# A change to a kernel

A Trainium2 kernel in raw Bass. Each change is traced through the code before it is run; then its result is given, and at the end why.

## The inputs

From the reference program:

~~~python
kernel_name = 'mk_gnn_resnorm_d2_gnn_r32_e14e48'
~~~

The reference program's inputs, by name, type and shape:

~~~text
x: float32 [3125, 64]
src: int32 [100000]
dst: int32 [100000]
edge_attr_3: float32 [100000, 3]
edge_weight1: float32 [100000, 1]
L0_gnn_Wi: float32 [128, 64]
L0_gnn_bi: float32 [128]
L0_gnn_Wq: float32 [4, 128, 128]
L0_gnn_bq: float32 [4, 128]
L0_gnn_Wk: float32 [4, 128, 128]
L0_gnn_bk: float32 [4, 128]
L0_gnn_Wv: float32 [4, 128, 128]
L0_gnn_bv: float32 [4, 128]
L0_gnn_Ws: float32 [4, 128, 128]
L0_gnn_bs: float32 [4, 128]
L0_gnn_Wbeta: float32 [4, 1, 384]
L0_gnn_ln_g: float32 [4, 128]
L0_gnn_ln_b: float32 [4, 128]
L0_gnn_W1: float32 [4, 512, 128]
L0_gnn_b1: float32 [4, 512]
L0_gnn_W2: float32 [4, 128, 512]
L0_gnn_b2: float32 [4, 128]
L0_gnn_Wo: float32 [64, 128]
L0_gnn_bo: float32 [64]
L1_gnn_mw1: float32 [144, 128]
L1_gnn_mb1: float32 [128]
L1_gnn_mw2: float32 [128, 64]
L1_gnn_mb2: float32 [64]
L1_gnn_uw1: float32 [128, 64]
L1_gnn_ub1: float32 [64]
L1_gnn_uw2: float32 [64, 64]
L1_gnn_ub2: float32 [64]
L1_gnn_ln_g: float32 [64]
L1_gnn_ln_b: float32 [64]
~~~

## The kernel

This version passes the check below. Parts that the changes do not touch are left out, as marked.

~~~python
from contextlib import ExitStack
import numpy as np
import concourse.bass as bass
from concourse import mybir
F32 = mybir.dt.float32
BF16 = mybir.dt.bfloat16
I32 = mybir.dt.int32
ALU = mybir.AluOpType
ACT = mybir.ActivationFunctionType
X = mybir.AxisListType.X
P = 128
N = 3125
E = 100000
L = 4
HEADS, DH = 8, 16
HID = HEADS * DH
NB = -(-N // P)
NPAD = NB * P
TILES = -(-E // P) + 2
PLACES = -(-E // P) + NB - 1
CH = 16
RING = 4
CHUNKS = -(-PLACES // CH)
V = CHUNKS * CH
VC = -(-V // P)
FULL, REM = CHUNKS // RING, CHUNKS % RING
G = 4
NG = CH // G
VW = DH + 1
KVW = HID + HEADS * VW
BW = 5
NI = NB // BW
NT = -(-NB // 4)
GW = BW * P
# ... lines 35 to 40 stand in the diff
STACK = P // NBASIS
QS, BAND = 2 * HID, KVW
VEC0_W = 3 * HID
VEC1 = {"bo": 0, "mb1": 64, "mb2": 192, "ub1": 256, "ub2": 320, "g": 384, "b": 448}
VEC1_W = 512
FIN_W = P + 64 + NB + 1
ASKED = ((0, 0), (1, 0), (0, 1), (2, 0), (1, 1), (3, 0), (2, 1), (3, 1), (4, 0), (4, 1))
PARTS = ((0, 3), (3, 6), (6, 9), (9, 12), (12, 14), (14, 16))
WITHIN = [m for m, (_, end) in enumerate(PARTS) if end % G]
assert NB % BW == 0 and REM > 1 and FULL % ROUNDS == 0
def build_program(nc, a, out):
    with ExitStack() as ctx:
        def sb(name, shape, dt=F32):
            return ctx.enter_context(nc.sbuf_tensor(name, shape, dt))
        def sem(name):
            return ctx.enter_context(nc.semaphore(name))
        def sems(name, n):
            return [sem(f"{name}{k}") for k in range(n)]
        bank = [ctx.enter_context(nc.psum_tensor(f"bank{k}", [P, 512], F32)) for k in range(8)]
# ... lines 60 to 66 stand in the diff
        eps = sb("eps", [P, 1])
        count = bank[4][:, 3 * P:4 * P]
        iota = sb("iota", [P, P])
        place = sb("place", [P, VC])
        centers = sb("centers", [P, 1])
        miss = sb("miss", [P, 1])
        spread = sb("spread", [3 * NG, NG, P], BF16)
# ... lines 74 to 76 left out
        xT = h[0:64, :, :].rearrange("p b k -> p (b k)")
        xn = sb("xn", [P, NB, 64])
        qs = sb("qs", [P, NB, QS])
        acc = sb("acc", [P, NB, HEADS * VW])
        flat_acc = acc[:, :, :].rearrange("p b k -> p (b k)")
        hT = [flat_acc[:, i * GA:i * GA + GW] for i in range(NI)]
# ... lines 83 to 93 stand in the diff
        cols = sb("cols", [P, 7])
        b_i = sb("b_i", [P, 1])
        w_2 = sb("w_2", [P, 4, HID])
# ... lines 97 to 99 left out
        vec1 = sb("vec1", [P, VEC1_W])
        w_o = sb("w_o", [P, 64])
        m_1 = sb("m_1", [64, 2 * HID])
        u_1 = sb("u_1", [64, 64])
        u_2 = sb("u_2", [64, 64])
        slots = sb("slots", [P, RING, CH, KVW])
        flat_slots = slots[:, :, :, :].rearrange("p a c k -> p (a c k)")
# ... lines 107 to 110 left out
        rcol = sb("rcol", [P, 2])
# ... lines 112 to 121 left out
        gap = sb("gap", [1, HEADS])
        shift = sb("shift", [P, HEADS])
# ... lines 124 to 165 left out
        su_f = flat_slots[:, 0:TILES]
        su_i = flat_slots[:, TILES:2 * TILES].bitcast(I32)
        su_o = flat_slots[:, 2 * TILES:3 * TILES]
        row = flat_slots[:, 9000:9000 + 12 * (NB + 1)].rearrange("p (a b) -> p a b", a=12)
        rowi = flat_slots[:, 9400:9400 + 4 * (NB + 1)].bitcast(I32).rearrange("p (a b) -> p a b", a=4)
        vt = flat_slots[:, 9600:9600 + 4 * VC].rearrange("p (a b) -> p a b", a=4)
        vti = sb("vti", [P, VC], I32)
        flat_qs = qs[:, :, :].rearrange("p b k -> p (b k)")
# ... lines 174 to 180 stand in the diff
        r_prev = oh_f[:, 2700:2700 + VC * P].rearrange("p (c e) -> p c e", c=VC)
# ... lines 182 to 203 stand in the diff
        x_ps, x_out, src_ps, dst_ps, pair_q, pair_s = sem("x_ps"), sem("x_out"), sem("src_ps"), sem("dst_ps"), sem("pair_q"), sem("pair_s")
        r_ps = sem("r_ps")
        t_in, t_ps, t_out = sem("t_in"), sem("t_ps"), sem("t_out")
        ffn_ps, ffn_act = sem("ffn_ps"), sem("ffn_act")
        composed, composed_kept, flag_ready, flag_ps, flag_out = sem("composed"), sem("composed_kept"), sem("flag_ready"), sem("flag_ps"), sem("flag_out")
        mean_ready, mean_ps, mean_out = sem("mean_ready"), sem("mean_ps"), sem("mean_out")
        hid_ps, hid_act, y_ps, y_ev = sem("hid_ps"), sem("hid_act"), sem("y_ps"), sem("y_ev")
        var_ready, var_ans = sem("var_ready"), sem("var_ans")
        h_new, a_ps, a_ev, tab_out, post = sem("h_new"), sem("a_ps"), sem("a_ev"), sem("tab_out"), sem("post")
        act_req, act_ans = sem("act_req"), sem("act_ans")
        node_done, acc_zero = sem("node_done"), sem("acc_zero")
# ... lines 215 to 217 left out
        oh_far = sem("oh_far")
        oh_made, sq_spread, ohT_made, q_spread = sem("oh_made"), sem("sq_spread"), sem("ohT_made"), sem("q_spread")
        spread_used, alpha_done, alpha_turned = sem("spread_used"), sem("alpha_done"), sem("alpha_turned")
        rcol_done, fwd_one, bwd_one = sem("rcol_done"), sem("fwd_one"), sem("bwd_one")
        rows_turned, rows_copied, carry_set = sem("rows_turned"), sem("rows_copied"), sem("carry_set")
        carries_packed = sem("carries_packed")
        f_done, b_done, cols_turned, cols_copied = sem("f_done"), sem("b_done"), sem("cols_turned"), sem("cols_copied")
        gap_done, shift_done, shift_spread, scale_done = sem("gap_done"), sem("shift_done"), sem("shift_spread"), sem("scale_done")
        fwd_two, bwd_two, max_done, arg_done = sem("fwd_two"), sem("bwd_two"), sem("max_done"), sem("arg_done")
        ex_done, ex_turned, w_done = sem("ex_done"), sem("ex_turned"), sem("w_done")
        acc_scaled, acc_done, part_ps = sem("acc_scaled"), sem("acc_done"), sem("part_ps")
# ... lines 229 to 235 stand in the diff
                   mean_ps, mean_out, hid_ps, hid_act, y_ps, y_ev, var_ready, var_ans,
                   max_done, node_done, ohT_made, oh_far, oh_made, sq_spread, one_set,
                   out_ready, post, q_spread, rbf_done, rcol_done, rows_copied, rows_turned,
# ... lines 239 to 250 left out
        def bc(ap, n):
            return ap.unsqueeze(1).to_broadcast([ap.shape[0], n, ap.shape[1]])
        def bcl(ap, n):
            return ap.unsqueeze(len(ap.shape)).to_broadcast([*ap.shape, n])
        def loaded(c, engine):
            _, values = nc.values_load_multi_w_load_instructions(
                place_blk[0:1, bass.ds(c * CH, CH)], [engine], min_val=0, max_val=NB - 1,
                skip_runtime_bounds_check_because="setup takes the minimum of every place's block and NB - 1, and counts from 0")
            return values
        block = ctx.enter_context(nc.Block())
# ... lines 261 to 275 stand in the diff
                load_indices(k, c)
            def load_indices(k, c):
                load_sources(k, c)
                load_terms(k, c)
            def load_sources(k, c):
                sp.dma_start(idx[:, k, :], src_e[:, bass.ds(c * CH, CH)]).then_inc(idx_in[k], 16)
            def load_terms(k, c):
                sp.dma_start(terms[:, k, :], flat_rel[:, bass.ds(c * CH * P, CH * P)].rearrange("f (j x) -> f j x", j=NG))\
                    .then_inc(terms_in[k], 16)
            def load_queries(l):
                sp.dma_start(w_qs[:, :], a["w_qs"][bass.ds(l * P, P), :]).then_inc(ld_q, 16)
                sp.dma_start(vec_qs[:, :], a["vec_qs"][bass.ds(l, 1), :].to_broadcast([P, QS])).then_inc(ld_q, 16)
            def load_keys(l):
                sp.dma_start(w_kv[:, :], a["w_kv"][bass.ds(l * P, P), :]).then_inc(ld_kv, 16)
                sp.dma_start(vec_kv[:, :], a["vec_kv"][bass.ds(l, 1), :].to_broadcast([P, KVW])).then_inc(ld_kv, 16)
            def load_layer(l):
                sp.wait_ge(h_new, START + 2 * NI * l)
                sp.dma_start(vec0[:, :], a["vec0"][bass.ds(l, 1), :].to_broadcast([P, VEC0_W])).then_inc(ld_layer, 16)
                sp.dma_start(cols[:, :], a["cols"][bass.ds(l * P, P), :]).then_inc(ld_layer, 16)
                sp.dma_start(w_1[:, :], a["w_1"][bass.ds(l * P, P), :]).then_inc(ld_layer, 16)
                sp.dma_start(w_2[:, :, :].rearrange("p a b -> p (a b)"), a["w_2"][bass.ds(l * P, P), :]).then_inc(ld_layer, 16)
            def store_table(l):
                for i in range(NI):
                    sp.wait_ge(a_ev, START + NB * l + BW * (i + 1))
                    sp.dma_start(kv_table[i * GW:(i + 1) * GW, :].rearrange("(b p) k -> p b k", p=P),
                                 kvst[:, i * BW:(i + 1) * BW, :]).then_inc(tab_out, 16)
            def stage_first(l):
                sp.wait_ge(spread_used, START + NG * CHUNKS * l)
                for k in range(RING):
                    load_indices(k, k)
            def stage_layer(l):
                with sp.Fori(1, FULL) as i:
                    for k in range(RING):
                        stage_indices(k, l, i)
                for k in range(REM):
# ... lines 311 to 316 stand in the diff
            sp.dma_start(flat_len.rearrange("(c p e) -> p c e", p=P, e=P), rows_l.bitcast(F32)).then_inc(su_len, 16)
            sp.wait_ge(su_taken, VC)
            for k in range(RING):
                load_sources(k, k)
            sp.wait_ge(su_flat, 1)
            sp.dma_start(flat_dst[1:1 + VC * P * P].rearrange("(c p e) -> p c e", p=P, e=P), r_dst).then_inc(su_dstd, 16)
            for at_end in (0, 1 + VC * P * P):
                sp.dma_start(flat_dst[at_end:at_end + 1].rearrange("(a b) -> a b", a=1), edge_word[:, 0:1]).then_inc(su_dstd, 16)
            sp.wait_ge(su_dstd, 48)
            for first, neighbour in ((0, r_prev), (2, r_next)):
                sp.dma_start(neighbour, flat_dst[first:first + VC * P * P].rearrange("(c p e) -> p c e", p=P, e=P)).then_inc(su_prev, 16)
# ... lines 328 to 333 left out
            sp.wait_ge(su_rst, 1)
            for i in range(2):
                for m in range(HEADS):
# ... lines 337 to 346 stand in the diff
                sp.wait_ge(a_ev, START + NB * (l + 1))
                load_keys(l + 1)
                sp.wait_ge(q_ev, START + NB * (l + 1))
# ... lines 350 to 357 left out
            for i in range(NI):
                sp.wait_ge(pair_s, START + 2 * (i + 1))
                sp.wait_ge(dst_ps, START + i + 1)
# ... lines 361 to 377 left out
        def _(pool):
            for s in counted:
                pool.sem_inc(s, START)
            pool.wait_ge(su_idx, 1)
            for c in range(VC):
                pool.indirect_dma_start(row_sets[:, c, :], None, a["edge_t"],
                                        bass.IndirectOffsetOnAxis(ap=vti[:, c:c + 1], axis=0)).then_inc(su_rows, 16)
            uses = [[pool.alloc_register(f"uses{k}_{j}") for j in range(NG)] for k in range(RING)]
            for k in range(RING):
                for j in range(NG):
# ... lines 388 to 399 stand in the diff
                    if isinstance(turn, int):
                        pool.wait_ge(slot_free[k][j], START + turn)
                    else:
                        pool.wait_ge(slot_free[k][j], START + used[j])
                        pool.reg_add(uses[k][j], uses[k][j], 1)
                    for t in range(j * G, min((j + 1) * G, places)):
                        pool.indirect_dma_start(slots[:, k, t, 0:width], None, table,
                                                bass.IndirectOffsetOnAxis(ap=idx[:, k, t:t + 1], axis=0))\
# ... lines 408 to 421 left out
        def _(act):
            def turned_onehots(g, j):
                act.wait_ge(sq_spread, START + NG * g + j + 1)
                act.wait_ge(q_spread, START + NG * g + max(j - 1, 0))
                act.activation(ohT[:, j % 2, :, :].rearrange("p a b -> p (a b)"), bank[j % 2][:, :], ACT.Relu,
                               bias=miss[:, 0:1], scale=-1.0).then_inc(ohT_made, 1)
            def onehots(l, g, k, prior):
                act.wait_ge(acc_done, START + CH * (l * CHUNKS + prior))
                for half in range(2):
# ... lines 431 to 434 left out
                    act.wait_ge(oh_far, START + CH * (l * (CHUNKS - 1) + prior) + (half + 1) * CH // 2)
                    act.activation(tiles, tiles, ACT.Relu, bias=1.0, scale=-1.0).then_inc(oh_made, 1)
            def attend_step(l, i, k, ahead):
# ... lines 438 to 454 left out
                act.wait_ge(acc_scaled, START + g)
# ... lines 456 to 463 left out
            def load_lengths(c, k):
                act.wait_ge(q_spread, START + NG * (L * CHUNKS + c - 1))
                act.dma_start(rbf[:, k % 2, :, :],
                              flat_len[bass.ds(c * CH * P, CH * P)].rearrange("(q je) -> q je", q=STACK).unsqueeze(1)
                              .to_broadcast([STACK, NBASIS, CH // STACK * P])).then_inc(len_in[k % 2], 16)
            def distances(nth, c, k):
                act.wait_ge(len_in[k % 2], 16 * nth)
                act.activation(rbf[:, k % 2, :, :], rbf[:, k % 2, :, :], ACT.Square, bias=centers[:, 0:1]).then_inc(sq_done, 1)
# ... lines 472 to 489 left out
                act.wait_ge(spread_used, START + NG * g + j + 1)
                s = slots[:, k, j * G:(j + 1) * G, HID:2 * HID]
                act.activation(s, s, ACT.Silu).then_inc(silu_done, 1)
# ... lines 493 to 499 stand in the diff
                                   bias=b_i[:, 0:1]).then_inc(in_act, 1)
            def keep_rows(l):
                for n in range(NT):
                    k = min(4, NB - 4 * n)
                    act.wait_ge(r_ps, START + NT * l + n + 1)
                    act.copy(h[:, 4 * n:4 * n + k, :], bank[n % 2][:, 0:k * P].rearrange("p (b k) -> p b k", b=k))\
                        .then_inc(h_ev, 1)
            def gate(l, i):
                act.wait_ge(act_req, START + NI * l + i + 1)
                act.activation(beta[:, i * BW:(i + 1) * BW], logit[:, 2, i * BW:(i + 1) * BW], ACT.Sigmoid).then_inc(act_ans, 1)
            def deviations(l, i):
                act.wait_ge(sums_ready, START + NI * l + i + 1)
                deviation(st[3], HID).then_inc(deviations_ready, 1)
            def x_deviations(i):
                act.wait_ge(x_sums, START + i + 1)
                deviation(x_dev, 64, st[1]).then_inc(x_devs, 1)
# ... lines 516 to 529 left out
            def turned_x(i):
                act.wait_ge(x_ps, START + i + 1)
                act.copy(xT[:, i * GW:i * GW + 4 * P], bank[0][0:64, :]).then_inc(x_out, 1)
                act.copy(xT[:, i * GW + 4 * P:(i + 1) * GW], bank[1][0:64, 0:P]).then_inc(x_out, 1)
            def sources(i):
                act.wait_ge(src_ps, START + i + 1)
                act.copy(kvst[:, i * BW:i * BW + 4, 0:HID], bank[0][:, :].rearrange("p (b k) -> p b k", b=4)).then_inc(pair_s, 1)
                act.copy(kvst[:, i * BW + 4, 0:HID], bank[1][:, 0:HID]).then_inc(pair_s, 1)
            def layer(l, last):
# ... lines 539 to 547 left out
                act.wait_ge(ld_layer, 64 * (l + 1))
# ... lines 549 to 569 left out
                if last:
                    for i in (NI - 2, NI - 1):
                        x_deviations(i)
# ... lines 573 to 578 stand in the diff
            load_lengths(0, 0)
            distances(1, 0, 0)
            basis(0, 0)
            turned_onehots(L * CHUNKS, 0)
            turned_onehots(L * CHUNKS, 1)
# ... lines 584 to 618 left out
        def _(pe):
            def spread_terms(g, turn, k, j):
                pe.wait_ge(terms_in[k], 16 * (turn + 1))
                pe.wait_ge(ohT_made, START + NG * g + max(j - 1, 0))
                pe.matmul(bank[j % 2][:, :], spread[:, j, :], terms[:, k, :], start=True, stop=True).then_inc(sq_spread, 1)
# ... lines 624 to 635 left out
            def add_up(g, k, j, width, done, base):
                pe.wait_ge(done, START + NG * base + j + 1)
                pe.wait_ge(oh_made, START + 2 * g + j // 2 + 1)
                for t in range(j * G, (j + 1) * G):
                    part = next(m for m in range(len(PARTS)) if PARTS[m][0] <= t < PARTS[m][1])
                    first, end = PARTS[part]
                    if t == first:
                        pe.wait_ge(acc_done, START + CH * g + (PARTS[part - 2][1] if part > 1 else PARTS[part - 2][1] - CH))
# ... lines 644 to 648 left out
                    elif t == end - 1:
                        mm.then_inc(part_ps, 1)
# ... lines 651 to 664 left out
            def attend_step(l, i, k, ahead):
# ... lines 666 to 687 left out
                pe.transpose(bank[4][:, P:2 * P], ex[:, :], ident[:, :]).then_inc(ex_turned, 1)
# ... lines 689 to 709 left out
            def message_step(i, k, ahead):
# ... lines 711 to 724 left out
                    spread_terms(n, turn_n, kn, 3)
                for j in (2, 3):
                    add_up(g, k, j, HID + 1, silu_done, c)
# ... lines 728 to 735 stand in the diff
                    pe.matmul(bank[2 + m % 2][:, 0:HALF], w_i[:, :], xT[:, m * HALF:(m + 1) * HALF],
                              start=True, stop=True).then_inc(in_ps, 1)
            def keys(l, i):
                pe.wait_ge(ld_kv, 32 * (l + 1))
                for b in range(BW):
                    m = BW * i + b
                    pe.wait_ge(a_ev, START + NB * l + max(m - 1, 0))
                    pe.matmul(bank[4 + m % 2 * 3][:, 0:BAND], hT[i][:, b * P:(b + 1) * P], w_kv[:, :], start=True, stop=True).then_inc(a_ps, 1)
            def queries(l):
                pe.wait_ge(ld_q, 32 * (l + 1))
                pe.wait_ge(a_ev, START + NB * (l + 1))
                for b in range(NB):
                    pe.wait_ge(q_ev, START + NB * l + max(b - 1, 0))
                    rows_b = hT[b // BW][:, b % BW * P:(b % BW + 1) * P]
                    pe.matmul(bank[6 + b % 2][:, 0:QS], rows_b, w_qs[:, :], start=True, stop=True).then_inc(s_ps, 1)
                    n = b // 4
                    if b % 4 == 0:
                        pe.wait_ge(h_ev, START + NT * l + max(n - 1, 0))
                    mm = pe.transpose(bank[n % 2][:, b % 4 * P:(b % 4 + 1) * P], rows_b, ident[:, :])
                    if b % 4 == 3 or b == NB - 1:
                        mm.then_inc(r_ps, 1)
            def turn_rows(l, i, last):
# ... lines 758 to 760 left out
                if last and i > 2:
                    pe.wait_ge(pair_s, START + 2 * (i - 2))
# ... lines 763 to 773 left out
            def contract(l, i, between=None):
                r = NI * l + i
                for s in range(2):
# ... lines 777 to 783 left out
                    mm.then_inc(f2_ps, 1)
            def outputs(i):
                pe.wait_ge(h_new, START + 2 * NI * (L - 1) + 2 * i + 2)
                pe.wait_ge(pair_q, START + 2 * max(i - 1, 0))
# ... lines 788 to 790 left out
                mm.then_inc(wo_ps, 1)
            def turn_x(i):
                pe.wait_ge(x_new, START + i + 1)
                pe.wait_ge(t_out, START + 2 * NI * (L - 1) + 2 * min(i + 3, NI))
                pe.wait_ge(pair_s, START + 2 * i)
                for b in range(BW):
                    mm = pe.transpose(bank[b // 4][0:64, (b % 4) * P:(b % 4 + 1) * P], xn[:, i * BW + b, :], ident[:, :])
                mm.then_inc(x_ps, 1)
            def pairs(i):
                pe.wait_ge(x_out, START + 2 * i + 2)
# ... lines 801 to 803 left out
                mm.then_inc(src_ps, 1)
                pe.wait_ge(pair_q, START + 2 * i)
                pe.wait_ge(wo_ev, START + min(i + 2, NI))
# ... lines 807 to 809 left out
                mm.then_inc(dst_ps, 1)
# ... lines 811 to 820 left out
            def layer(l, last):
                queries(l)
                blocks = block_numbers(0)
                pe.wait_ge(h_ev, START + NT * (l + 1))
# ... lines 825 to 832 left out
                pe.wait_ge(ld_layer, 64 * (l + 1))
# ... lines 834 to 851 left out
            for c in range(VC):
                mm = pe.transpose(bank[5 if c < 4 else 0][0:1, c % 4 * P:(c % 4 + 1) * P], vt[:, 3, c:c + 1], ident[:, :])
            mm.then_inc(su_blk, 1)
            for i in range(NI):
                pe.wait_ge(in_act, START + 2 * i + 2)
                keys(0, i)
            for n, rows_x in enumerate([r_src, r_rel]):
                pe.wait_ge(su_turn, n + 1)
                for c in range(VC):
                    k = n * VC + c
                    if k >= 2:
                        pe.wait_ge(su_taken, k - 1)
# ... lines 864 to 869 stand in the diff
            blocks = block_numbers(0)
            pe.wait_ge(ld_basis, 32)
            pe.matmul(bank[5][:, 0:64], m_2T, u_1b, start=True, stop=True)
            pe.matmul(bank[5][0:NB, 64:P], mb2_rows, u_1b, start=True, stop=True).then_inc(composed, 1)
            pe.wait_ge(rbf_done, START + 1)
            front(L * CHUNKS, turn_of(L, 0, 0), 0, blocks, 0)
# ... lines 876 to 903 left out
            pe.transpose(bank[4][0:NB, 0:P], logit[:, 1, :], ident[:, :]).then_inc(flag_ps, 1)
# ... lines 905 to 922 left out
        def _(dve):
# ... lines 924 to 932 left out
            dve.memset(all_ones, 1.0)
            dve.memset(eps[:, :], 1e-5)
            dve.memset(row[:, :, :], 0.0)
# ... lines 936 to 950 stand in the diff
            step(dve.tensor_scalar(row[:, 3, :], rp, float(P - 1), None, ALU.add))
            step(dve.tensor_copy(rowi[:, 0, :], row[:, 3, :]))
            step(dve.tensor_scalar(rowi[:, 1, :], rowi[:, 0, :], 7, None, ALU.arith_shift_right))
            step(dve.tensor_copy(row[:, 4, :], rowi[:, 1, :]))
            step(dve.tensor_tensor(row[:, 5, 0:NB], row[:, 4, 1:NB + 1], row[:, 2, 0:NB], ALU.subtract))
            step(dve.tensor_tensor_scan(row[:, 7, 0:NB], ones[:, 0:NB], row[:, 5, 0:NB], 0.0, op0=ALU.mult, op1=ALU.add))
            step(dve.tensor_tensor(row[:, 8, 0:NB], row[:, 7, 0:NB], row[:, 5, 0:NB], ALU.subtract))
# ... lines 958 to 964 stand in the diff
                    step(dve.scalar_tensor_tensor(out=row[:, 11, 0:NB], in0=row[:, 7, 0:NB], scalar=place[:, c:c + 1], in1=w,
                                                  op0=ALU.is_le, op1=ALU.mult, accum_out=vt[:, k, c:c + 1]))
            step(dve.tensor_tensor(vt[:, 2, :], vt[:, 1, :], place[:, :], ALU.add))
            step(dve.tensor_scalar(vt[:, 2, :], vt[:, 2, :], float(TILES - 1), None, ALU.min))
            step(dve.tensor_scalar(vt[:, 3, :], vt[:, 0, :], float(NB - 1), None, ALU.min))
            dve.tensor_copy(vti[:, :], vt[:, 2, :]).then_inc(su_idx, 1)
            step(dve.tensor_scalar(vt[:, 1, :], vt[:, 0, :], float(P), None, ALU.mult))
            def onehots(g, k, c, half):
                H = CH // 2
                dve.tensor_tensor(oh[:, k % 2, half * H:(half + 1) * H, :], bc(count[:, :], H),
                                  bcl(rel_e[:, bass.ds(c * CH + half * H, H)], P), ALU.is_equal).then_inc(oh_made, 1)
            def add_place(g, turn, k, t, blocks, width):
                part = next(m for m in range(len(PARTS)) if PARTS[m][0] <= t < PARTS[m][1])
                first, end = PARTS[part]
                if t == first and end % G == 0:
                    dve.wait_ge(slot_free[k][end // G - 1], START + turn + 1)
                elif t == first:
                    dve.wait_ge(part_ps, START + len(WITHIN) * g + WITHIN.index(part) + 1)
                dve.wait_ge(acc_done, START + CH * g + t)
                a_t, o = acc[:, blocks[t], 0:width], (t - first) * HEADS * VW
                dve.tensor_tensor(a_t, a_t, bank[6 + part % 2][:, o:o + width], ALU.add).then_inc(acc_done, 1)
# ... lines 986 to 990 left out
            def multiply(g, l, i, k, j):
# ... lines 992 to 994 left out
                dve.tensor_tensor(keys, keys, bank[2 + j % 2][:, :].rearrange("p (t k) -> p t k", t=G),
                                  ALU.mult).then_inc(spread_used, 1)
            def sum_heads(g, k, j):
                dve.wait_ge(spread_used, START + NG * g + j + 1)
                dve.tensor_reduce(alpha[:, :, j * G:(j + 1) * G].rearrange("p h t -> p t h"),
                                  slots[:, k, j * G:(j + 1) * G, 0:HID].rearrange("p t (h d) -> p t h d", h=HEADS),
# ... lines 1001 to 1007 stand in the diff
                dve.wait_ge(rcol_done, START + g + 1)
                dve.tensor_tensor_scan(bwd[:, ::-1], rst_b[:, c, :], aT[:, ::-1], -BIG, op0=ALU.add, op1=ALU.max)\
                    .then_inc(bwd_one, 1)
                dve.tensor_copy(f_in[:, 0, :, 0:1], f_out[:, :, CH:CH + 1]).then_inc(carry_set, 1)
            def carries(g, c):
# ... lines 1013 to 1016 left out
                dve.tensor_tensor_scan(f_out[:, :, :].rearrange("p h t -> p (h t)"),
                                       f_in[:, 1, :, :].rearrange("p h t -> p (h t)"),
                                       f_in[:, 0, :, :].rearrange("p h t -> p (h t)"), -BIG, op0=ALU.add, op1=ALU.max)\
                    .then_inc(f_done, 1)
                dve.wait_ge(rows_copied, START + 2 * g + 2)
                dve.tensor_tensor_scan(b_out[:, :, :].rearrange("p h t -> p (h t)")[:, ::-1],
                                       b_in[:, 1, :, :].rearrange("p h t -> p (h t)")[:, ::-1],
                                       b_in[:, 0, :, :].rearrange("p h t -> p (h t)")[:, ::-1], -BIG,
                                       op0=ALU.add, op1=ALU.max).then_inc(b_done, 1)
                dve.wait_ge(f_done, START + g + 1)
                dve.wait_ge(b_done, START + g + 1)
                dve.tensor_copy(c_row[:, :, :].rearrange("p a (h t) -> p a h t", h=HEADS), c_out).then_inc(carries_packed, 1)
# ... lines 1029 to 1035 stand in the diff
                turn = turn_of(l, i, k)
                g = l * CHUNKS + c
                n, kn, i_n = g + 1, (k + 1) % RING, i + (k + 1) // RING
                aT = bank[4][:, 0:P]
                R, Rb = rst[:, c, :], rst_b[:, c, :]
# ... lines 1041 to 1052 left out
                dve.wait_ge(acc_done, START + CH * g)
                a_0 = acc[:, blocks[0], :].rearrange("p (h k) -> p h k", h=HEADS)
                dve.tensor_tensor(a_0, a_0, bcl(scale[:, :], VW), ALU.mult).then_inc(acc_scaled, 1)
# ... lines 1056 to 1059 left out
                def weigh(j):
                    vals = slots[:, k, j * G:(j + 1) * G, HID:KVW].rearrange("p t (h k) -> p t h k", h=HEADS)
                    dve.tensor_tensor(vals, vals, bcl(exs[:, j * G:(j + 1) * G, :], VW), ALU.mult).then_inc(w_done, 1)
# ... lines 1063 to 1071 left out
                dve.wait_ge(acc_scaled, START + g + 1)
# ... lines 1073 to 1128 left out
            def projected_keys(l, i):
                dve.wait_ge(ld_kv, 32 * (l + 1))
# ... lines 1131 to 1162 left out
            def attended(l, i, step):
# ... lines 1164 to 1168 left out
                for b in range(BW):
                    ins = dve.scalar_tensor_tensor(out=spare[:, b, :], in0=o_c[i][:, b, :], scalar=1.0, in1=w02[:, :],
                                                   op0=ALU.mult, op1=ALU.mult,
                                                   accum_out=logit[:, 0, i * BW + b:i * BW + b + 1])
# ... lines 1173 to 1205 left out
            def new_x(i, step):
                y, z = t2[:, :, 0:64], t2[:, :, 64:128]
                dve.wait_ge(wo_ps, START + i + 1)
                dve.tensor_tensor(y, bank[4][:, 0:BW * 64].rearrange("p (b k) -> p b k", b=BW),
                                  bc(vec1[:, VEC1["bo"]:VEC1["bo"] + 64], BW), ALU.add).then_inc(wo_ev, 1)
                dve.wait_ge(wo_ev, START + i + 1)
# ... lines 1212 to 1216 left out
                dve.tensor_reduce(st[1][:, :], z, axis=X, op=ALU.add).then_inc(x_sums, 1)
                dve.wait_ge(x_devs, START + i + 1)
                step(dve.reciprocal(st[0][:, :], x_dev[:, :]))
                dve.tensor_tensor(xn[:, group(i), :], y, bcl(st[0][:, :], 64), ALU.mult).then_inc(x_new, 1)
                dve.wait_ge(x_new, START + i + 1)
            def destinations(i):
                bias = vec1[:, VEC1["mb1"]:VEC1["mb1"] + HID]
                dve.wait_ge(dst_ps, START + i + 1)
                dve.tensor_tensor(qs[:, i * BW:i * BW + 4, 0:HID], bank[7][:, :].rearrange("p (b k) -> p b k", b=4),
                                  bc(bias, 4), ALU.add).then_inc(pair_q, 1)
                dve.tensor_tensor(qs[:, i * BW + 4, 0:HID], bank[4][:, 0:HID], bias, ALU.add).then_inc(pair_q, 1)
            def finish_group(l, i, step, last):
# ... lines 1229 to 1231 left out
                dve.wait_ge(sums_ready, START + NI * l + min(i + 3, NI))
# ... lines 1233 to 1235 left out
            def layer(l, last):
# ... lines 1237 to 1245 left out
                dve.wait_ge(acc_done, START + CH * CHUNKS * (l + 1))
# ... lines 1247 to 1274 left out
            def take(k):
                dve.wait_ge(su_turned, k + 1)
                dst, c = (src_e, rel_e)[k // VC], k % VC
                dve.tensor_copy(dst[:, c * P:(c + 1) * P], bank[2 + k % 2][:, 0:P]).then_inc(su_taken, 1)
            for i in range(NI):
                projected_keys(0, i)
            dve.wait_ge(su_blk, 1)
            dve.tensor_copy(place_blk[:, 0:4 * P], bank[5][0:1, :])
            dve.tensor_copy(place_blk[:, 4 * P:V], bank[0][0:1, 0:V - 4 * P]).then_inc(su_blocks, 1)
            dve.wait_ge(su_rows, 16 * VC)
# ... lines 1285 to 1292 left out
            step(dve.tensor_scalar(r_ok, r_rel, 0.0, None, ALU.is_ge))
            step(dve.tensor_scalar(r_dst, r_rel, float(P), None, ALU.is_lt))
            step(dve.tensor_tensor(r_ok, r_ok, r_dst, ALU.mult))
            step(dve.scalar_tensor_tensor(out=r_dst, in0=rows_f, scalar=1.0, in1=r_ok, op0=ALU.add, op1=ALU.mult))
            dve.tensor_scalar(r_dst, r_dst, -1.0, None, ALU.add).then_inc(su_flat, 1)
            for k in range(VC, 2 * VC):
                take(k)
            step(dve.tensor_scalar(r_near, r_rel, -1.0, float(P), ALU.max, ALU.min))
# ... lines 1301 to 1323 stand in the diff
            P1 = K_LAYER * L + K_LAST
            v1 = lambda name, w=64: bc(vec1[:, VEC1[name]:VEC1[name] + w], BW)
            dve.wait_ge(tab_out, 16 * NI * (L + 1))
            dve.wait_ge(x_new, START + NI)
            dve.memset(slots[:, :, :, 2 * HID:2 * HID + 1], 1.0).then_inc(one_set, 1)
            dve.memset(acc[:, :, :], 0.0).then_inc(acc_zero, 1)
            dve.wait_ge(one_set, START + 1)
            dve.wait_ge(acc_zero, START + L + 1)
            onehots(L * CHUNKS, 0, 0, 0)
            onehots(L * CHUNKS, 0, 0, 1)
# ... lines 1334 to 1339 left out
            dve.tensor_tensor(flag_bias, bc(bank[5][0:NB, 64:P], NB), bcl(ident[0:NB, 0:NB], 64), ALU.mult).then_inc(composed_kept, 1)
            dve.tensor_tensor(xn[:, :, :], xn[:, :, :], bc(vec1[:, VEC1["b"]:VEC1["b"] + 64], NB), ALU.add).then_inc(one_set, 1)
# ... lines 1342 to 1346 left out
            dve.wait_ge(acc_done, START + CH * CHUNKS * (L + 1))
# ... lines 1348 to 1351 left out
            for i in range(NI):
                dve.tensor_tensor(mean[i], acc[:, group(i), 0:HID], bcl(beta[:, group(i)], HID), ALU.mult).then_inc(mean_ready, 1)
            def centered(i, m):
# ... lines 1355 to 1359 left out
                dve.tensor_reduce(var_of[n], sq, axis=X, op=ALU.add).then_inc(var_ready, 1)
# ... lines 1361 to 1375 left out
            def sent(i):
# ... lines 1377 to 1379 left out
                dve.tensor_tensor(out_rows[i], y_rows[i], bcl(inv_of[n], 64), ALU.mult).then_inc(out_ready, 1)
# ... lines 1381 to 1397 left out
def lay_out(inp):
# ... lines 1399 to 1433 left out
    a["iota"] = np.tile(np.arange(P, dtype=np.float32), (P, 1))
# ... lines 1435 to 1438 left out
    spread = z(3, NG, NG, P)
    for j in range(NG):
        spread[0, j, j], spread[1, j, j], spread[2, j, j] = 1.0, 1.0, -2.0 * n_p
    a["spread"] = spread.reshape(3 * NG, NG, P)
    a["centers"] = np.tile(-np.linspace(0.0, 10.0, NBASIS, dtype=np.float32), STACK)[:, None]
# ... lines 1444 to 1455 left out
~~~

## The check

Each version is built for the chip and then run in the instruction-level simulator with its race detector on. The run must end, and the outputs must be finite and agree with the reference within bounds. A version can fail by a data race, a semaphore race, a deadlock, NaN or inf, wrong values, a read of memory that it has not written, or a refusal by the build. The simulator fills memory that was never written with NaN and refuses most reads of bytes that still belong to an earlier tile.

## Change 1, to the kernel above

~~~diff
--- before.py
+++ after.py
@@ -35,6 +35,10 @@
 GA = BW * HEADS * VW
 HALF = GW // 2
 BIG = 1.0e30
+RW = P + 4
+SPAN = TILES
+HEAD = 512
+NEAR = RING
 ROUNDS = 4
 START = (RING - 1) * NG + 1
 NBASIS = 16
@@ -60,7 +64,7 @@
         kv_table = nc.dram_tensor("kv_table", [NPAD, KVW], F32, kind="Internal").ap()
         src_table = nc.dram_tensor("src_table", [NPAD, HID], F32, kind="Internal").ap()
         flat_dst = nc.dram_tensor("flat_dst", [VC * P * P + P], F32, kind="Internal").ap()
-        flat_rst = nc.dram_tensor("flat_rst", [2, CH, VC * HEADS, P], BF16, kind="Internal").ap()
+        flat_rst = nc.dram_tensor("flat_rst", [2, CH, VC * HEADS, RW], BF16, kind="Internal").ap()
         flat_len = nc.dram_tensor("flat_len", [VC * P * P], F32, kind="Internal").ap()
         flat_rel = nc.dram_tensor("flat_rel", [3, VC * P * P], BF16, kind="Internal").ap()
         ident = sb("ident", [P, P])
@@ -83,11 +87,10 @@
         src_e = sb("src_e", [P, VC * P], I32)
         rel_e = sb("rel_e", [P, VC * P])
         place_blk = sb("place_blk", [1, V], I32)
-        resets = sb("resets", [P, 2, CHUNKS, P], BF16)
-        rst = resets[:, 0, :, :]
-        rst_b = resets[:, 1, :, :]
-        rst_sum = sb("rst_sum", [P, CHUNKS, 2])
-        cont = sb("cont", [1, CHUNKS])
+        resets = sb("resets", [P, 2, CHUNKS, RW], BF16)
+        rst = resets[:, 0, :, 0:P]
+        rst_b = resets[:, 1, :, 0:P]
+        rst_ends = resets[:, :, :, :].bitcast(F32)[:, :, :, P // 2:RW // 2]
         w_qs = sb("w_qs", [P, QS])
         w_kv = sb("w_kv", [P, BAND])
         w_1 = sb("w_1", [P, 4 * HID])
@@ -174,7 +177,6 @@
         row_sets = flat_qs[:, 0:3 * VC * P].bitcast(I32).rearrange("p (c x) -> p c x", c=VC)
         rows_i, rows_d, rows_l = [row_sets[:, :, m * P:(m + 1) * P] for m in range(3)]
         rows_f = flat_qs[:, 3 * VC * P:4 * VC * P].rearrange("p (c e) -> p c e", c=VC)
-        rst_r = flat_slots[:, 13000:13000 + CHUNKS * P // 2].bitcast(BF16).rearrange("p (c e) -> p c e", c=CHUNKS)
         r_dst = oh_f[:, 0:VC * P].rearrange("p (c e) -> p c e", c=VC)
         r_rel = oh_f[:, 900:900 + VC * P].rearrange("p (c e) -> p c e", c=VC)
         r_ok = oh_f[:, 1800:1800 + VC * P].rearrange("p (c e) -> p c e", c=VC)
@@ -182,22 +184,27 @@
         all_ones = flat_slots[:, 10400:10400 + P]
         w_i = flat_slots[0:64, 10200:10200 + HID]
         r_next = r_ok
-        r_bf = flat_slots[:, 8200:8200 + VC * P].bitcast(BF16).rearrange("p (i c e) -> p i c e", i=2, c=VC)
+        r_words = flat_slots[:, 13000:13000 + VC * RW].rearrange("p (i c e) -> p i c e", i=2, c=VC)
+        r_bf = flat_slots[:, 13000:13000 + VC * RW].bitcast(BF16).rearrange("p (i c e) -> p i c e", i=2, c=VC)
+        below, chosen, diagonal = [flat_slots[:, 10530 + m * 30:10530 + m * 30 + NB + 1] for m in range(3)]
+        full_rows, tail_count, head_count, total = [flat_slots[0:NB + 1, 10620 + m:10621 + m] for m in range(4)]
+        limit_row, limit = flat_slots[:, 10630:10630 + NB + 1], flat_slots[:, 10660:10661]
+        first_dst = flat_slots[:, 10661:10662]
         r_src = flat_slots[:, 7300:7300 + VC * P].rearrange("p (c e) -> p c e", c=VC)
         spread_f = flat_slots[0:3 * NG, 12000:12000 + NG * P].rearrange("p (j e) -> p j e", j=NG)
         r_terms = flat_slots[:, 9800:9800 + 3 * VC * P // 2].bitcast(BF16).rearrange("p (f c e) -> p f c e", f=3, c=VC)
         r_near = flat_qs[:, 4 * VC * P:5 * VC * P].rearrange("p (c e) -> p c e", c=VC)
         r_sq = flat_qs[:, 5 * VC * P:6 * VC * P].rearrange("p (c e) -> p c e", c=VC)
         edge_word = flat_slots[0:1, 9700:9702]
-        ld_const, ld_w1, ld_layer, ld_dst = sem("ld_const"), sem("ld_w1"), sem("ld_layer"), sem("ld_dst")
+        ld_const, ld_count, ld_rows, ld_layer, ld_dst = sem("ld_const"), sem("ld_count"), sem("ld_rows"), sem("ld_layer"), sem("ld_dst")
         su_step, su_count, su_idx, su_rows = sem("su_step"), sem("su_count"), sem("su_idx"), sem("su_rows")
         su_flat, su_prev, su_rst, su_tabs = sem("su_flat"), sem("su_prev"), sem("su_rst"), sem("su_tabs")
         su_turn, su_turned, su_taken = sem("su_turn"), sem("su_turned"), sem("su_taken")
         su_len, su_rstd, su_dstd = sem("su_len"), sem("su_rstd"), sem("su_dstd")
-        su_blk, su_blocks, su_rev = sem("su_blk"), sem("su_blocks"), sem("su_rev")
+        su_blk, su_blocks = sem("su_blk"), sem("su_blocks")
         su_terms, su_termsd, terms_in = sem("su_terms"), sem("su_termsd"), sems("terms_in", RING)
         in_ps, in_act, s_ps, q_ev, h_ev = sem("in_ps"), sem("in_act"), sem("s_ps"), sem("q_ev"), sem("h_ev")
-        ld_q, ld_kv, f2_ps, weighed = sem("ld_q"), sem("ld_kv"), sem("f2_ps"), sem("weighed")
+        ld_q, ld_kv, f2_ps, su_far = sem("ld_q"), sem("ld_kv"), sem("f2_ps"), sem("su_far")
         wo_ps, wo_ev, x_new = sem("wo_ps"), sem("wo_ev"), sem("x_new")
         sums_ready, deviations_ready, x_sums, x_devs = sem("sums_ready"), sem("deviations_ready"), sem("x_sums"), sem("x_devs")
         x_dev = sb("x_dev", [P, BW])
@@ -229,7 +236,7 @@
         len_in, sq_done, rbf_done, ld_basis = sems("len_in", 2), sem("sq_done"), sem("rbf_done"), sem("ld_basis")
         silu_done, one_set = sem("silu_done"), sem("one_set")
         out_ready, out_sent = sem("out_ready"), sem("out_sent")
-        counted = [sums_ready, deviations_ready, x_sums, x_devs, in_ps, in_act, s_ps, q_ev, h_ev, f2_ps, weighed, wo_ps, wo_ev, x_new, x_ps, x_out, src_ps, dst_ps, r_ps, pair_q, pair_s, a_ev, a_ps, acc_done, part_ps, acc_scaled, acc_zero, act_ans, act_req,
+        counted = [sums_ready, deviations_ready, x_sums, x_devs, in_ps, in_act, s_ps, q_ev, h_ev, f2_ps, wo_ps, wo_ev, x_new, x_ps, x_out, src_ps, dst_ps, r_ps, pair_q, pair_s, a_ev, a_ps, acc_done, part_ps, acc_scaled, acc_zero, act_ans, act_req,
                    alpha_done, alpha_turned, arg_done, b_done, bwd_one, bwd_two, carries_packed,
                    carry_set, cols_copied, cols_turned, ex_done, ex_turned, f_done, ffn_act,
                    ffn_ps, fwd_one, fwd_two, gap_done, h_new, composed, composed_kept, flag_ready, flag_ps, flag_out, mean_ready,
@@ -261,15 +268,16 @@
         @block.sync
         def _(sp):
             sp.dma_start(su_i, a["dst_t"].rearrange("t e -> (t e)").rearrange("(p t) -> p t", p=P)).then_inc(ld_dst, 16)
-            for dst, name in ((ident[:, :], "ident"), (iota[:, :], "iota"), (place[:, :], "place"),
-                              (centers[:, :], "centers"), (w_i[:, :], "w_i"), (w_o[:, :], "w_o"),
-                              (m_1[:, :], "m_1"),
-                              (u_1[:, :], "u_1"), (u_2[:, :], "u_2"), (miss[:, :], "miss"), (spread_f, "spread")):
-                sp.dma_start(dst, a[name]).then_inc(ld_const, 16)
-            sp.dma_start(xT, a["xT"]).then_inc(ld_const, 16)
-            sp.dma_start(b_i[:, :], a["b_i"]).then_inc(ld_const, 16)
-            sp.dma_start(vec1[:, :], a["vec1"].to_broadcast([P, VEC1_W])).then_inc(ld_const, 16)
-            sp.dma_start(xn[:, :, :], a["x"].rearrange("(b p) k -> p b k", p=P)).then_inc(ld_const, 16)
+            for dst, name in ((iota[:, :], "iota"), (place[:, :], "place"), (ident[:, :], "ident")):
+                sp.dma_start(dst, a[name]).then_inc(ld_count, 16)
+            for dst, name in ((w_i[:, :], "w_i"), (b_i[:, :], "b_i"), (xT, "xT")):
+                sp.dma_start(dst, a[name]).then_inc(ld_rows, 16)
+            def load_rest():
+                for dst, name in ((centers[:, :], "centers"), (w_o[:, :], "w_o"), (m_1[:, :], "m_1"),
+                                  (u_1[:, :], "u_1"), (u_2[:, :], "u_2"), (miss[:, :], "miss"), (spread_f, "spread")):
+                    sp.dma_start(dst, a[name]).then_inc(ld_const, 16)
+                sp.dma_start(vec1[:, :], a["vec1"].to_broadcast([P, VEC1_W])).then_inc(ld_const, 16)
+                sp.dma_start(xn[:, :, :], a["x"].rearrange("(b p) k -> p b k", p=P)).then_inc(ld_const, 16)
             def stage_indices(k, l, i):
                 c = RING * i + k
                 sp.wait_ge(spread_used, START + NG * (l * CHUNKS + c - RING + 1))
@@ -311,6 +319,7 @@
                     stage_indices(k, l, FULL)
             load_keys(0)
             load_queries(0)
+            load_rest()
             load_layer(0)
             store_table(0)
             sp.wait_ge(su_rows, 16 * VC)
@@ -337,10 +346,12 @@
                     sp.dma_start(flat_rst[i].rearrange("t (c m) e -> m t c e", m=HEADS)[m], r_bf[m * CH:(m + 1) * CH, i, :, :])\
                         .then_inc(su_rstd, 16)
             sp.wait_ge(su_rstd, 16 * 2 * HEADS)
-            for i, turned_table in enumerate((rst, rst_r)):
-                sp.dma_start(turned_table.rearrange("p c e -> p (c e)"),
-                             flat_rst[i][:, 0:CHUNKS, :].rearrange("t c e -> t (c e)").unsqueeze(0).to_broadcast([HEADS, CH, CHUNKS * P]))\
-                    .then_inc(su_tabs, 16)
+            for first, end, landed_all in ((0, NEAR, su_tabs), (NEAR, CHUNKS, su_far)):
+                for i in range(2):
+                    sp.dma_start(resets[:, i, first:end, :].rearrange("p c e -> p (c e)"),
+                                 flat_rst[i][:, first:end, :].rearrange("t c e -> t (c e)").unsqueeze(0)
+                                 .to_broadcast([HEADS, CH, (end - first) * RW])).then_inc(landed_all, 16)
+            sp.wait_ge(su_far, 32)
             with sp.Fori(0, L - 1) as l:
                 stage_layer(l)
                 stage_first(l + 1)
@@ -388,12 +399,10 @@
                     pool.reg_mov(uses[k][j], 0)
             def gather_chunk(k, turn, l, table, width, places=CH):
                 used = [pool.snap(uses[k][j]) for j in range(NG)]
-                if k == 1:
-                    pool.wait_ge(su_rstd, 16 * 2 * HEADS)
                 if k == 2:
                     pool.wait_ge(su_termsd, 48)
                 if k == 3:
-                    pool.wait_ge(su_rev, 1)
+                    pool.wait_ge(su_rstd, 16 * 2 * HEADS)
                 pool.wait_ge(tab_out, 16 * NI * (l + 1))
                 pool.wait_ge(idx_in[k], 16 * (turn + 1))
                 for j in range(NG):
@@ -493,7 +502,7 @@
             def deviation(out, width, sums=st[5]):
                 return act.activation(out[:, :], sums[:, :], ACT.Sqrt, bias=eps[:, 0:1], scale=1.0 / width)
             def start_rows():
-                act.wait_ge(ld_const, 16 * 15)
+                act.wait_ge(ld_rows, 48)
                 for m in range(2 * NI):
                     act.wait_ge(in_ps, START + m + 1)
                     act.activation(hT[m // 2][:, m % 2 * HALF:(m % 2 + 1) * HALF], bank[2 + m % 2][:, 0:HALF], ACT.Gelu,
@@ -573,6 +582,7 @@
                         turned_x(i)
                         sources(i)
             start_rows()
+            act.wait_ge(ld_const, 16 * 9)
             with act.Fori(0, L - 1) as l:
                 layer(l, False)
             layer(L - 1, True)
@@ -728,8 +738,14 @@
                     if ahead:
                         rows(n, kn, j, blocks, c)
             pe.wait_ge(su_count, 1)
-            pe.matmul(bank[7][:, 0:NB + 1], all_ones, row[:, 0, :], start=True, stop=True).then_inc(su_count, 1)
-            pe.wait_ge(ld_const, 16 * 15)
+            pe.matmul(bank[7][:, 0:NB + 1], all_ones, below, start=True, stop=True)
+            pe.matmul(bank[7][0:NB + 1, 32:33], below, all_ones[:, 0:1], start=True, stop=True).then_inc(su_count, 1)
+            pe.wait_ge(su_count, 3)
+            pe.matmul(bank[5][0:NB + 1, 0:HEAD], chosen, su_f[:, 0:HEAD], start=True, stop=True)
+            pe.matmul(bank[6][0:NB + 1, 0:SPAN - HEAD], chosen, su_f[:, HEAD:SPAN], start=True, stop=True).then_inc(su_count, 1)
+            pe.wait_ge(su_count, 5)
+            pe.matmul(bank[7][:, 64:64 + NB + 1], all_ones[0:NB + 1, :], diagonal[0:NB + 1, :], start=True, stop=True).then_inc(su_count, 1)
+            pe.wait_ge(ld_rows, 48)
             def start_rows():
                 for m in range(2 * NI):
                     pe.wait_ge(in_act, START + max(m - 1, 0))
@@ -864,6 +880,7 @@
                     pe.transpose(bank[2 + k % 2][:, 0:P], rows_x[:, c, :], ident[:, :]).then_inc(su_turned, 1)
             pe.wait_ge(su_taken, 2 * VC)
             pe.wait_ge(su_blocks, 1)
+            pe.wait_ge(ld_const, 16 * 9)
             with pe.Fori(0, LAST) as l:
                 layer(l, False)
             layer(LAST, True)
@@ -936,15 +953,30 @@
             dve.memset(shift[:, :], 0.0)
             dve.memset(f_in[:, :, :, :], -BIG)
             dve.memset(b_in[:, :, :, :], -BIG)
+            dve.memset(vt[:, 0, :], 0.0)
             step(dve.memset(edge_word[:, :], -5.0))
+            dve.wait_ge(ld_count, 48)
+            dve.tensor_scalar(limit, place[:, 0:1], float(P), None, ALU.mult)
+            step(dve.tensor_scalar(limit_row, iota[:, 0:NB + 1], float(P), None, ALU.mult))
             dve.wait_ge(ld_dst, 16)
+            step(dve.tensor_copy(first_dst, su_i[:, 0:1]))
+            dve.tensor_scalar(below, limit_row, first_dst, None, ALU.is_gt).then_inc(su_count, 1)
             step(dve.tensor_copy(su_f, su_i))
-            for b in range(1, NB + 1):
-                step(dve.tensor_scalar(su_o, su_f, float(b * P), None, ALU.is_lt, ALU.add, accum_out=row[:, 0, b:b + 1]))
-            dve.memset(vt[:, 0, :], 0.0).then_inc(su_count, 1)
             dve.wait_ge(su_count, 2)
             rp = row[:, 1, :]
-            step(dve.tensor_copy(rp, bank[7][:, 0:NB + 1]))
+            dve.tensor_scalar(full_rows, bank[7][0:NB + 1, 32:33], -1.0, 0.0, ALU.add, ALU.max)
+            step(dve.tensor_scalar(row[:, 0, :], bank[7][:, 0:NB + 1], -1.0, 0.0, ALU.add, ALU.max))
+            dve.tensor_scalar(chosen, row[:, 0, :], place[:, 0:1], None, ALU.is_equal).then_inc(su_count, 1)
+            dve.wait_ge(su_count, 4)
+            su_low = su_o[0:NB + 1, :]
+            dve.tensor_scalar(su_low[:, 0:HEAD], bank[5][0:NB + 1, 0:HEAD], limit[0:NB + 1, :], None, ALU.is_lt, ALU.add, accum_out=head_count)
+            step(dve.tensor_scalar(su_low[:, HEAD:SPAN], bank[6][0:NB + 1, 0:SPAN - HEAD], limit[0:NB + 1, :], None, ALU.is_lt, ALU.add,
+                                   accum_out=tail_count))
+            step(dve.scalar_tensor_tensor(out=total, in0=full_rows, scalar=float(SPAN), in1=head_count, op0=ALU.mult, op1=ALU.add))
+            step(dve.tensor_tensor(total, total, tail_count, ALU.add))
+            dve.tensor_scalar(diagonal[0:NB + 1, :], ident[0:NB + 1, 0:NB + 1], total, None, ALU.mult).then_inc(su_count, 1)
+            dve.wait_ge(su_count, 6)
+            step(dve.tensor_copy(rp, bank[7][:, 64:64 + NB + 1]))
             step(dve.tensor_copy(rowi[:, 0, :], rp))
             step(dve.tensor_scalar(rowi[:, 1, :], rowi[:, 0, :], 7, None, ALU.arith_shift_right))
             step(dve.tensor_copy(row[:, 2, :], rowi[:, 1, :]))
@@ -958,7 +990,6 @@
             step(dve.scalar_tensor_tensor(out=row[:, 9, 0:NB], in0=row[:, 8, 0:NB], scalar=-1.0, in1=row[:, 2, 0:NB],
                                           op0=ALU.mult, op1=ALU.add))
             step(dve.tensor_tensor(row[:, 10, 0:NB - 1], row[:, 9, 1:NB], row[:, 9, 0:NB - 1], ALU.subtract))
-            dve.wait_ge(ld_const, 16 * 15)
             step(dve.tensor_copy(count, iota[:, :]))
             for c in range(VC):
                 for k, w in ((0, ones[:, 0:NB]), (1, row[:, 10, 0:NB])):
@@ -1001,7 +1032,7 @@
                                   axis=X, op=ALU.add).then_inc(alpha_done, 1)
             def first_scans(g, c):
                 dve.wait_ge(rows_turned, START + g)
-                dve.tensor_scalar(rcol[:, :], rst_sum[:, c, :], 0.0, None, ALU.add).then_inc(rcol_done, 1)
+                dve.tensor_scalar(rcol[:, :], rst_ends[:, :, c, 0], 0.0, None, ALU.add).then_inc(rcol_done, 1)
                 dve.wait_ge(alpha_turned, START + g + 1)
                 aT = bank[4][:, 0:P]
                 dve.tensor_tensor_scan(fwd[:, :], rst[:, c, :], aT, -BIG, op0=ALU.add, op1=ALU.max).then_inc(fwd_one, 1)
@@ -1029,7 +1060,7 @@
                 dve.tensor_tensor(gap[:, :], f_in[:, 0, :, 0], b_out[:, :, 0], ALU.subtract).then_inc(gap_done, 1)
                 dve.wait_ge(gap_done, START + g + 1)
                 dve.wait_ge(shift_spread, START + g)
-                dve.tensor_scalar(shift[0:1, :], gap[:, :], 0.0, cont[:, bass.ds(c, 1)], ALU.min, ALU.mult)\
+                dve.tensor_scalar(shift[0:1, :], gap[:, :], 0.0, rst_ends[0:1, 0, c, 1:2], ALU.min, ALU.mult)\
                     .then_inc(shift_done, 1)
             def attend_step(l, i, k, ahead):
                 c = RING * i + k
@@ -1301,23 +1332,22 @@
             step(dve.tensor_copy(r_terms[:, 2, :, :], r_near))
             step(dve.tensor_tensor(r_sq, r_near, r_near, ALU.mult))
             step(dve.tensor_copy(r_terms[:, 0, :, :], r_sq))
+            dve.wait_ge(ld_const, 16 * 9)
             step(dve.tensor_copy(spread[:, :, :], spread_f))
             dve.tensor_tensor(r_terms[:, 1, :, :], r_sq, r_terms[:, 0, :, :], ALU.subtract).then_inc(su_terms, 1)
             dve.wait_ge(su_flat, 1)
             dve.wait_ge(su_prev, 32)
             dve.tensor_tensor(r_prev, r_dst, r_prev, ALU.not_equal)
             step(dve.tensor_tensor(r_next, r_dst, r_next, ALU.not_equal))
-            dve.tensor_scalar(r_bf[:, 0, :, :], r_prev, -BIG, None, ALU.mult)
-            dve.tensor_scalar(r_bf[:, 1, :, :], r_next, -BIG, None, ALU.mult).then_inc(su_rst, 1)
+            dve.tensor_scalar(r_bf[:, 0, :, 0:P], r_prev, -BIG, None, ALU.mult)
+            dve.tensor_scalar(r_words[:, 0, :, RW // 2 - 1], r_prev[:, :, 0], -1.0, 1.0, ALU.mult, ALU.add)
+            dve.tensor_scalar(r_words[:, 1, :, RW // 2 - 1], r_prev[:, :, 0], -1.0, 1.0, ALU.mult, ALU.add)
+            step(dve.tensor_scalar(r_bf[:, 1, :, 0:P], r_next[:, :, ::-1], -BIG, None, ALU.mult))
+            dve.tensor_reduce(r_words[:, :, :, P // 2], r_bf[:, :, :, 0:P], axis=X, op=ALU.add).then_inc(su_rst, 1)
             dve.wait_ge(su_len, 16)
             dve.wait_ge(su_taken, 2 * VC)
             begin_layer(0, Steps(post, START))
             dve.wait_ge(su_tabs, 32)
-            step(dve.tensor_reduce(rst_sum[:, :, 0], rst[:, :, :], axis=X, op=ALU.add))
-            step(dve.tensor_copy(rst_b[:, :, :], rst_r[:, :, ::-1]))
-            step(dve.tensor_reduce(rst_sum[:, :, 1], rst_b[:, :, :], axis=X, op=ALU.add))
-            dve.tensor_scalar(cont[:, :], rst[0:1, :, 0], -1.0, None, ALU.is_ge).then_inc(su_rev, 1)
-            dve.wait_ge(su_rev, 1)
             with dve.Fori(0, L - 1) as l:
                 layer(l, False)
             layer(L - 1, True)
~~~

### Trace

1. Inventory, in diff order.
- Constants: RW = 132, SPAN = 784, HEAD = 512, NEAR = 4.
- `flat_rst` rows grow to RW. `resets` becomes [P,2,51,132] bf16, with `rst`, `rst_b` and `rst_ends` as views. `rst_sum`, `cont` and `rst_r` go.
- `r_bf` moves to word 13000 with an fp32 twin, `r_words`. Small scratch columns appear at 10530..10661.
- Semaphores: `ld_count`, `ld_rows`, `su_far` come; `ld_w1`, `su_rev`, `weighed` go.
- SP: loads split three ways, `load_rest()` comes later, and the reset tables load in near and far parts.
- Pool: slot 1 loses its wait; slot 3 waits `su_rstd`.
- ACT, PE: new load waits. PE: five counting matmuls in banks 7, 5, 6. DVE: new count, new reset rows.

2. Counting, first round. `su_i` is p-major, 128*784 = 100352 words, equal to TILES*P. `limit_row[b]` = 128b, and `first_dst` is each partition's first value. Is `below` ready for PE? `all_ones`, `limit_row` and `first_dst` all precede it, the last two through `step`, and `below` raises `su_count` to 1. PE writes `bank[7][:, 0:26]` and `bank[7][0:26, 32:33]` = below.T @ ones, shape [26,1]. The second start clears the bank's bits but not its data, as the Trainium skill's PSUM page says, so columns 0:26 survive. The count becomes 2.

3. Second round. `full_rows` and `row[:, 0, :]` hold count-1, floored at 0. At b=0 the count is 0 and partition 0 is chosen; nothing is below 0, so total 0. At b=25 all 128 partitions start below 3200 (partition 127 starts at word 99568, a real edge), so index 127 and total = 127*784 plus its count. A middle b chooses the partition holding the boundary. This needs block-sorted edges, which the use of `rp` as a row pointer already requires. `place[:, 0]` being p agrees with `vt[:, 2]` adding place to form the tile index. `lay_out`'s padding lines are left out; the old comparison also had to leave pads uncounted.

4. `chosen` raises 3, after `step(su_f)`, so both operands of the next matmuls are complete. Outputs are [26,512] in bank 5, exactly 2 KiB, and [26,272] in bank 6. PE raises 4. DVE counts with the per-partition `limit`, reading one PSUM tensor input. `head_count` is written before the stepped tail op, so both are finished before `total`. `diagonal` raises 5, PE writes `bank[7][:, 64:90]` and raises 6, and DVE copies it. Each wait value has one ordered predecessor although two engines increment `su_count`. Values reach 100000 times 1.0, 17 bits in fp32 operands.

5. Bank reuse. Could `keys` overwrite bank 7 before the rp copy? Keys follow the transposes of `vt[:, 3]`, whose guard is in left-out lines, but those values are computed after the copy and any valid guard must follow it. `start_rows` uses banks 2 and 3 only. The column count in bank 4, 384:512, is clear of the new banks.

6. Scratch overlap. `below` ends at 10556, `chosen` at 10586, `diagonal` at 10616; scalars are 10620..10623, `limit_row` 10630..10656, then 10660 and 10661. `all_ones` is 10400..10528 and `w_i` ends at 10328. `r_terms` spans 9800..11144 and overlaps them, but DVE writes it long after `su_count` 6, and for `w_i` after `projected_keys(0, i)`, whose `a_ps` waits follow PE's `start_rows`. `spread_f` at 12000..12512 is clear.

7. Loads. `ld_count` is three DMAs, 48; `ld_rows` three, 48; `load_rest` 7+2 = 9, 144. DVE's `ident`, `place`, `iota` uses follow 48. PE's `ident` reads come after `su_count` 5, which carries DVE's wait. `w_i`, `xT`, `b_i` are guarded by `ld_rows` on both PE and ACT. `spread_f` is read after the DVE wait for 144. ACT and PE wait for 144 before the layers. SP reaches `load_rest` without waiting on these consumers, so no cycle arises.

8. Slots, 4224 words each. Slot 1 is 4224..8448 and still holds `r_src`, 7300..8196. With its wait gone, can a gather overwrite it under PE's transpose? The gather needs `idx_in[1]`; SP issues that load after `sp.wait_ge(su_taken, VC)`, and seven takes mean all seven `r_src` transposes were done. The race does not occur. Slot 3 starts at 12672 and holds `r_words`, 13000..13924; its last reader is the DMA counted by `su_rstd`, 256. Slot 2 keeps `su_termsd`, whose data follow the spread copy.

9. Reset rows. RW/2 = 66: bf16 0:128 fill words 0..63, the reduction fills word 64, and both i planes get word 65. No byte sent is unwritten. The unstepped i=0 write precedes the stepped i=1 write in the same queue, the reduction comes after that step, and its increment releases SP. The largest sum is 1.28e32, finite in fp32. The i=1 row is now reversed at source, replacing the old reversed copy. Old `cont` was (rst >= -1) at e=0, t=0; the new word 1 - r_prev is the same 0 or 1.

10. Table load. DRAM index c*8+m matches place/16, and 51 ≤ 56. The near slice is 4*132 elements, the far one 47*132, with source and destination equal in element count. `rst_ends[:, :, c, 0]` is [P,2], matching `rcol`; the scalar at `1:2` is [1,1]. `resets` grows 816 bytes while 408 and 204 leave: net 204, small.

11. Do far chunks race? DVE waits `su_tabs` only. Chunk 4's indices come from `stage_indices` with i=1, issued by SP after `sp.wait_ge(su_far, 32)`. Its gather and multiply therefore follow the far tables. `first_scans` reads `rcol` data before waiting `alpha_turned`; could that read precede the gather? That wait needs the same DVE's sums for this chunk, so they must be earlier in its order or the kernel would hang. The early read is thus ordered too. Middle chunk 24 and last chunk 50 follow likewise.

12. Removed names: `weighed` and `ld_w1` have no printed use left; left-out lines cannot be checked. The semaphore total rises by one.

13. Weighing: no fault found. The riskiest new access is the far part of `resets`, closed by `sp.wait_ge(su_far, 32)` ahead of `stage_layer`. Residual doubt lies in the 4-D bitcast and the hidden lines. The forecast is a pass.

Verdict before the run: it passes the check (chance of passing: 84 in 100).

### Result

The version passed the check. It also gave the right result on a Trainium2 chip.

## Why change 1 passed

A near version failed with a semaphore race:

~~~text
SemaphoreRace: DVE (I-15712) waits for semaphore $112 su_tabs >= 32, which can be met by SP (I-128) (incremented it to 16), SP (I-129) (incremented it to 32) and also by SP (I-130) (incremented it to 48), SP (I-131) (incremented it to 64): on hardware the wait may pass after either.
~~~

From that version to this one:

~~~diff
--- before.py
+++ after.py
@@ -205,5 +205,5 @@
         su_terms, su_termsd, terms_in = sem("su_terms"), sem("su_termsd"), sems("terms_in", RING)
         in_ps, in_act, s_ps, q_ev, h_ev = sem("in_ps"), sem("in_act"), sem("s_ps"), sem("q_ev"), sem("h_ev")
-        ld_q, ld_kv, f2_ps, weighed = sem("ld_q"), sem("ld_kv"), sem("f2_ps"), sem("weighed")
+        ld_q, ld_kv, f2_ps, su_far = sem("ld_q"), sem("ld_kv"), sem("f2_ps"), sem("su_far")
         wo_ps, wo_ev, x_new = sem("wo_ps"), sem("wo_ev"), sem("x_new")
         sums_ready, deviations_ready, x_sums, x_devs = sem("sums_ready"), sem("deviations_ready"), sem("x_sums"), sem("x_devs")
@@ -237,5 +237,5 @@
         silu_done, one_set = sem("silu_done"), sem("one_set")
         out_ready, out_sent = sem("out_ready"), sem("out_sent")
-        counted = [sums_ready, deviations_ready, x_sums, x_devs, in_ps, in_act, s_ps, q_ev, h_ev, f2_ps, weighed, wo_ps, wo_ev, x_new, x_ps, x_out, src_ps, dst_ps, r_ps, pair_q, pair_s, a_ev, a_ps, acc_done, part_ps, acc_scaled, acc_zero, act_ans, act_req,
+        counted = [sums_ready, deviations_ready, x_sums, x_devs, in_ps, in_act, s_ps, q_ev, h_ev, f2_ps, wo_ps, wo_ev, x_new, x_ps, x_out, src_ps, dst_ps, r_ps, pair_q, pair_s, a_ev, a_ps, acc_done, part_ps, acc_scaled, acc_zero, act_ans, act_req,
                    alpha_done, alpha_turned, arg_done, b_done, bwd_one, bwd_two, carries_packed,
                    carry_set, cols_copied, cols_turned, ex_done, ex_turned, f_done, ffn_act,
@@ -347,10 +347,10 @@
                         .then_inc(su_rstd, 16)
             sp.wait_ge(su_rstd, 16 * 2 * HEADS)
-            for first, end in ((0, NEAR), (NEAR, CHUNKS)):
+            for first, end, landed_all in ((0, NEAR, su_tabs), (NEAR, CHUNKS, su_far)):
                 for i in range(2):
                     sp.dma_start(resets[:, i, first:end, :].rearrange("p c e -> p (c e)"),
                                  flat_rst[i][:, first:end, :].rearrange("t c e -> t (c e)").unsqueeze(0)
-                                 .to_broadcast([HEADS, CH, (end - first) * RW])).then_inc(su_tabs, 16)
-            sp.wait_ge(su_tabs, 64)
+                                 .to_broadcast([HEADS, CH, (end - first) * RW])).then_inc(landed_all, 16)
+            sp.wait_ge(su_far, 32)
             with sp.Fori(0, L - 1) as l:
                 stage_layer(l)
~~~

The easiest place to break is the split of the reset-table load. Four DMAs on the SP queue now fill `resets`: two for chunks 0 to 3, two for chunks 4 to 50. DVE starts the layers after `dve.wait_ge(su_tabs, 32)`, so exactly the two near DMAs must be able to satisfy that wait. The loop header `((0, NEAR, su_tabs), (NEAR, CHUNKS, su_far))` ensures this: only they increment `su_tabs`.

The near version put all four on `su_tabs`. Its message names DVE (I-15712) waiting for 32, with SP (I-128) and (I-129) as one way to meet it and (I-130) and (I-131) as another. The Trainium skill's DMA page gives the reason: each of up to 16 engines posts its own part of the increment, and two DMAs in flight on one semaphore can fill each other's count. The wait could pass with near rows still missing. SP's later wait for 64 on `su_tabs` did not order DVE's wait for 32.

The far rows are protected separately. `sp.wait_ge(su_far, 32)` needs the full count of both far DMAs and stands before `stage_layer(l)`, which issues the index loads from chunk 4 on. A gather waits for `idx_in[k]`, so work on chunk 4 follows the far tables.

The trace in hindsight. The forecast was right. Step 11 decided it with `sp.wait_ge(su_far, 32)`, but it covers only the far rows. No step asks whether far DMAs could meet DVE's wait for 32, the near version's fault, so the reasons are incomplete.

Step 12 is false: "The semaphore total rises by one". `ld_count` and `ld_rows` replace `ld_w1`, `su_far` replaces `weighed`, and `su_rev` goes: three added, three removed, total unchanged.

Step 11's early `rcol` read rests on left-out lines of `attend_step`, argued from a hang that would otherwise occur. Steps 3 and 5 lean on unseen padding and an unseen guard. The passing result removes the doubts about the bitcast view and the padding for this input; the chip result was also right.

To carry over. When one load is split into several DMAs and an early consumer waits for only some of them, check that the partial count can be met by those DMAs alone, and that the rest either have their own semaphore or are ordered after that wait or after the increments it counts, with a full-count wait ahead of their first use.
